# A change to a kernel

A Trainium2 kernel in raw Bass. Each change is traced through the code before it is run; then its result is given, and at the end why.

## The inputs

From the reference program:

~~~python
kernel_name = 'mk_gnn_preln_d4_gnn_r32_772ee2'
~~~

The reference program's inputs, by name, type and shape:

~~~text
x: float32 [3125, 96]
src: int32 [53125]
dst: int32 [53125]
edge_attr_4: float32 [53125, 4]
L0_gnn_W_in: float32 [96, 96]
L0_gnn_b_in: float32 [96]
L0_gnn_gcn_W: float32 [3, 96, 96]
L0_gnn_gcn_b: float32 [3, 96]
L0_gnn_W_out: float32 [96, 96]
L0_gnn_b_out: float32 [96]
L1_gnn_W_node: float32 [96, 96]
L1_gnn_b_node: float32 [96]
L1_gnn_g_node: float32 [96]
L1_gnn_beta_node: float32 [96]
L1_gnn_W_edge: float32 [4, 96]
L1_gnn_b_edge: float32 [96]
L1_gnn_g_edge: float32 [96]
L1_gnn_beta_edge: float32 [96]
L1_gnn_W_msg: float32 [288, 96]
L1_gnn_b_msg: float32 [96]
L1_gnn_g_msg: float32 [96]
L1_gnn_beta_msg: float32 [96]
L2_gnn_W: float32 [96, 96]
L2_gnn_att_src: float32 [96]
L2_gnn_att_dst: float32 [96]
L2_gnn_bias: float32 [96]
L3_gnn_Wl: float32 [96, 96]
L3_gnn_bl: float32 [96]
L3_gnn_Wr: float32 [96, 96]
L3_gnn_gamma: float32 [96]
L3_gnn_beta: float32 [96]
~~~

## The kernel

This version passes the check below. Parts that the changes do not touch are left out, as marked.

~~~python
import concourse.bass as bass
import numpy as np
from concourse import mybir
from contextlib import ExitStack
DT = mybir.dt
ALU = mybir.AluOpType
ACT = mybir.ActivationFunctionType
AX = mybir.AxisListType
N, E, D, DE = 3125, 53125, 96, 4
P = 125
B = N // P
T = E // P
W = 20
NWIN = -(-N // W)
NPAD = N + 1
U = 12
S = -(-(T + NWIN - 1) // U) * U
BANKS = 6
PER_WAIT = 4
REGS = U + U // PER_WAIT
HOTS = 16
RC, RR = 5, T // 5
ROUND = 12582912.0
G = 5
NG = B // G
STAT_GROUPS = [(i * 2000, 4, 500) for i in range(26)] + [(52000, 3, 375)]
STAT_AT = {l * 7 * B + 8 + 16 * i: 9 * l + i for l in range(3) for i in range(9)}
PB = [(b * 500, min(500, N - b * 500)) for b in range(7)]
DST = PB[-1:] + PB[:-1]
NCH = T // G
# ... lines 31 to 38 stand in the diff
BN_EPS = 1e-5
WEIGHT_BOUND = 1.0e30
STEPS = [(k, i) for k in range(len(DST)) for i in range(B)]
LEAD = 8
SLOTS = 6
ESLOTS = 3
NEG_SLOPE, SOFTMAX_EPS = 0.2, 1e-16
EXPONENT = 0x7F800000
LN_SCALE = 4096.0
def build_program(nc, x, dst_tiles, src_tiles, dst_lanes, dst_runs, src_runs, src_last_steps, edge_attr_T, weights_T,
                  weights_msg_edge, edge_W, edge_cols, bias_rows, out):
    fp32, fp16, bf16, i32, i16, u32 = DT.float32, DT.float16, DT.bfloat16, DT.int32, DT.int16, DT.uint32
    ctx = ExitStack()
    with ctx:
        def sb(name, shape, dt):
            return ctx.enter_context(nc.sbuf_tensor(name, shape, dt))
        def sem(name):
            return ctx.enter_context(nc.semaphore(name))
        def carver(region):
            at = [0]
            def take(lanes, words):
                piece = region[0:lanes, at[0]:at[0] + words]
                at[0] += words
                assert at[0] <= region.shape[1], at[0]
                return piece
# ... lines 64 to 68 left out
        CT_dram = nc.dram_tensor("lent_counts", [P, B - LENT, N], fp16).ap()
        F_runs = F_dram.rearrange("(p j) c -> p j c", p=P)
        S_runs = S_dram.rearrange("(p j) c -> p j c", p=P)
        CT = sb("counts_T", [P, B, NPAD], fp16)
        CT_words = CT[:, :, :].rearrange("p b n -> p (b n)").bitcast(fp32)
        NWORDS = B * NPAD // 2
        CT_own = [CT[:, :, :].rearrange("p b n -> p (b n)")[:, 0:(B - 1) * (NPAD + P)].rearrange("p (b w) -> p b w", b=B - 1)[:, :, 0:P],
# ... lines 76 to 78 left out
        AR = sb("arena", [128, 9125], fp32)
# ... lines 80 to 84 left out
        node_id = sb("node_id", [P, B], fp32)
# ... lines 86 to 89 left out
        row_of = sb("row_of", [P, 2, B], i32)
        bn_rows = sb("bn_rows", [P, 2, D], fp32)
        W3 = sb("W3", [D, D], fp32)
        eW = sb("eW", [96 + DE + 1, D], fp32)
# ... lines 94 to 96 left out
        take = carver(CT_words[:, NWORDS - SETUP:NWORDS])
        rows = take(1, 8 * T).rearrange("p (r t) -> p r t", r=8)
        rows_i = take(1, 2 * T).bitcast(i32).rearrange("p (r t) -> p r t", r=2)
        cols = take(RR, 3 * RC).rearrange("p (r c) -> p r c", r=3)
        e_dst = take(RR, RC * P).bitcast(i32)
        e_src = take(RR, RC * P).bitcast(i32)
        f_q, f_r = take(RR, RC * P), take(RR, RC * P)
        sel = take(RR, RC * S // 2).bitcast(fp16).rearrange("p (c s) -> p c s", c=RC)
        sel_a = take(RR, S // 2).bitcast(fp16)
        tq = take(RR, 4 * RC * P // 2 ).bitcast(fp16).rearrange("p (q c i) -> p q c i", q=4, c=RC)
        wrow = take(P, S)
        trow = take(P, S)
        take = carver(AR)
# ... lines 110 to 112 left out
        slot_table = take(1, S // U * REGS).bitcast(i32).rearrange("p (g r) -> p g r", r=REGS)
        steps_upto = take(1, 2 * P).bitcast(i32)
# ... lines 115 to 117 left out
        run_ring = take(P, 2 * T).bitcast(i32).rearrange("p (r t) -> p r t", r=2)
        node_edge, counted = take(P, 2 * B), take(P, 2 * B)
        run_last = take(P, 1).bitcast(i32)
        ones_b = take(P, 1).bitcast(bf16)[:, 0:1]
        wlast, wdiv = below_words[0:1, 0:S], below_words[0:1, S:2 * S]
        wsign = [below_words[0:P, 2 * S:3 * S], below_words[0:P, 4 * S:5 * S]]
        iota_w = below_words[:, 3 * S:3 * S + B * W // 2].bitcast(i16)
        upto_col = counted[:, 2 * B - 2:2 * B]
        hotsL = below_words[:, 3 * S + B * W // 2:3 * S + B * W // 2 + HOTS * 64]
        onehotL = hotsL.bitcast(bf16).rearrange("p (r k) -> p r k", r=HOTS)[:, :, 0:P]
        X_words = X[:, :, :].rearrange("p b c -> p (b c)")
        onehotR = [half[:, r * (B * W // 2):(r + 1) * (B * W // 2)].bitcast(fp16) for half in (hotsR, X_words) for r in range(HOTS // 2)]
        def hot(s):
            return (s - (S - HOTS // 2)) % HOTS
        iota_n = X[:, :, :].rearrange("p b c -> p (b c)").bitcast(i16)[:, 0:3126]
        take = carver(AR)
        take(P, 4 * G * P)
        squares = take(P, G * P)
        SO, Dr = (take(P, 2 * G * D).rearrange("p (s k c) -> p s k c", s=2, k=G) for _ in range(2))
        same = take(P, T)
        QB = take(P, 2 * G * D).rearrange("p (s k c) -> p s k c", s=2, k=G)
        take(P, 4 * G)
        Z = take(P, 4 * G * D).rearrange("p (s k c) -> p s k c", s=4, k=G)
        dst_last = take(P, 1).bitcast(i32)
# ... lines 142 to 148 stand in the diff
                                               *range(5150, 5150 + 10 * P, P)]]
# ... lines 150 to 164 stand in the diff
        acc = take(P, 500)
        att = take(P, SLOTS * 500).rearrange("p (s n) -> p s n", s=SLOTS)
        dst_rows = take(P, 4 * 500).rearrange("p (s r n) -> p s r n", s=2, r=2)
        OX = take(P, 4 * D).rearrange("p (c d) -> p c d", c=4)
        outF = take(D + 1, 500)
        a_src_abs, a_src_lin, a_src_key = take(P, B), take(P, B), take(P, B)
        ends = take(P, 2)
        span, inv_span = take(P, 1), take(P, 1)
        cmax, dst_lin, dst_abs = (take(P, B) for _ in range(3))
        deg = sb("deg", [P, B], fp32)
        valid = sb("valid", [P, B], fp32)
        a_src, a_dst = valid[:, :], dinv[:, :]
        dst_first = sb("dst_first", [P, 1], i32)
        H = AR[0:P, 0:2400].rearrange("p (b c) -> p b c", c=D)
        SPL = AR[0:P, 2400:4800].bitcast(fp16).rearrange("p (s b c) -> p s b c", s=2, c=D)
        take = carver(AR[:, 4800:6000])
        top_spread = take(P, P)
        maxima = take(P, len(PB))
        top, half_scale, unscale = take(P, 1), take(P, 1), take(P, 1)
        dinv_unscaled = take(P, B)
        spare = take(P, 2 * 500)
        attr = spare[0:96 + DE + 1, :].rearrange("p (s w) -> p s w", s=2)
        tcol = spare[0:D, 0:D + 1]
        Y = AR[0:P, 2400:4800].rearrange("p (b c) -> p b c", c=D)
        TB = AR[0:D + 1, 6000:9125]
        TMP = [AR[0:P, 6000 + n0:6000 + n0 + nn // P * D].rearrange("p (b c) -> p b c", c=D) for n0, nn in PB]
        PS = ctx.enter_context(nc.psum_tensor("PS", [128, 4096], fp32))
# ... lines 192 to 199 left out
        gathered = PS[0:D, 3072:3572]
        slots = [PS[0:P, 512 * k:512 * k + B * W] for k in range(BANKS)]
        PSO = [PS[0:D + 1, 512 * k:512 * k + 512] for k in range(2)]
        EXPS = [PS[0:P, 512 * k:512 * k + 512] for k in range(2, 5)]
        side = PS[0:P, 2560:3072]
        lin_row, abs_row = PS[0:P, 3072:3584], PS[0:P, 3584:4096]
        PSA = lin_row.rearrange("p (c n) -> p c n", c=4)
        outT = abs_row.rearrange("p (c n) -> p c n", c=4)
        att_w = sem("att_w")
        ends_ready, ends_psum = sem("ends_ready"), sem("ends_psum")
        att_cols, max_step, acc_T, terms_ready, row_psum, row_sbuf = (
            sem("att_cols"), sem("max_step"), sem("acc_T"), sem("terms_ready"), sem("row_psum"), sem("row_sbuf"))
        abs_done, att_added, exp_done, w_done, att_psum = (
            sem("abs_done"), sem("att_added"), sem("exp_done"), sem("w_done"), sem("att_psum"))
        out_sbuf, out_T, out_read = sem("out_sbuf"), sem("out_T"), sem("out_read")
        ox_ready, tanh_done = sem("ox_ready"), sem("tanh_done")
        d_zero = [sem(f"d_zero{k}") for k in range(5)]
        zeros_set = sem("zeros_set")
        ct_done, ct_stored, ct_back = sem("ct_done"), sem("ct_stored"), sem("ct_back")
        split_p, src_loaded, src_read = sem("split_p"), sem("src_loaded"), sem("src_read")
        last_rows = sem("last_rows")
        src_hots, src_hots_used, by_pe_ready, y_free = (
            sem("src_hots"), sem("src_hots_used"), sem("by_pe_ready"), sem("y_free"))
        attr_ones, sq_read, sq_total = sem("attr_ones"), sem("sq_read"), sem("sq_total")
# ... lines 224 to 231 stand in the diff
        pq_ready, p_stored, q_stored, q_first, d_scattered = (
            sem("pq_ready"), sem("p_stored"), sem("q_stored"), sem("q_first"), sem("d_scattered"))
        pre_psum, pre_relu, src_in, z_ready, q_step, s_step, y_done, sq_done, sq_summed, rpart_psum = (
            sem("pre_psum"), sem("pre_relu"), sem("src_in"), sem("z_ready"), sem("q_step"), sem("s_step"), sem("y_done"),
            sem("sq_done"), sem("sq_summed"), sem("rpart_psum"))
        last_idx, last_here, tails_hot, lanes_iota = sem("last_idx"), sem("last_here"), sem("tails_hot"), sem("lanes_iota")
        ld_dst, ld_last, node_part_done, layer_done = sem("ld_dst"), sem("ld_last"), sem("node_part_done"), sem("layer_done")
        def reach(eng, s, v):
            if not isinstance(v, int) or v > 0:
                eng.wait_ge(s, v)
        def chunks(eng, body):
            for c in range(5):
                body(0, c)
            with eng.Fori(0, (NCH - 9) // 4) as it:
                for c in range(5, 9):
                    body(it, c)
            for c in range(5, 9):
                body((NCH - 9) // 4, c)
        def ring(it, c, n):
            return c % n, it * (4 // n) + c // n
        def gathers_upto(it, c):
            slot, used = ring(it, c, 4)
            if isinstance(it, int) and it == 0 and c < BY_PE:
                return 16 * G * (used + 1)
            return used * (16 * (G - 1)) + 16 * (G - 1) + (32 if slot == 0 else 16)
        def share_at(it, c):
# ... lines 258 to 263 stand in the diff
        pool_consts = sem("pool_consts")
        dve_chain = sem("dve_chain")
        step_rows, step_cols, tile_tables, step_tables, step_tables_used = (
            sem("step_rows"), sem("step_cols"), sem("tile_tables"), sem("step_tables"), sem("step_tables_used"))
        runs_below, runs_below_sum, run_rows_known, runs_counted = (
            sem("runs_below"), sem("runs_below_sum"), sem("run_rows_known"), sem("runs_counted"))
        run_rows_here = [sem(f"run_rows_here{k}") for k in range(2)]
        upto_cols, win_tables, win_iota, hots_zero = sem("upto_cols"), sem("win_tables"), sem("win_iota"), sem("hots_zero")
        onehots, step_counts, window_out, slot_free = sem("onehots"), sem("step_counts"), sem("window_out"), sem("slot_free")
        h_ready, hT_psum, hT_sbuf = sem("h_ready"), sem("hT_psum"), sem("hT_sbuf")
        prod_psum, prod_used = sem("prod_psum"), sem("prod_used")
        top_ready = sem("top_ready")
        split_ready, agg_psum, agg_sbuf = sem("split_ready"), sem("agg_psum"), sem("agg_sbuf")
        var_ready, std_ready = sem("var_ready"), sem("std_ready")
        y_ready, bn_sum = sem("y_ready"), sem("bn_sum")
        tb_ones = sem("tb_ones")
        out_ready, stored = sem("out_ready"), sem("stored")
        block = ctx.enter_context(nc.Block())
        @block.sync
        def _(sp):
            sp.dma_start(rows_i[:, 0, :], dst_lanes[0:1, :]).then_inc(ld_rows, 16)
            sp.dma_start(rows_i[:, 1, :], dst_lanes[P - 1:P, :]).then_inc(ld_rows, 16)
            sp.dma_start(e_dst.rearrange("p (c i) -> p c i", c=RC), dst_tiles.rearrange("(c r) i -> r c i", c=RC)).then_inc(ld_edges, 16)
            sp.dma_start(e_src.rearrange("p (c i) -> p c i", c=RC), src_tiles.rearrange("(c r) i -> r c i", c=RC)).then_inc(ld_edges, 16)
            with nc.allow_non_contiguous_dma(reason="the last dst of each run"):
                sp.dma_start(run_last, dst_runs[:, T - 1:T]).then_inc(ld_edges, 16)
# ... lines 290 to 295 left out
            for t in range(4):
                sp.dma_start(eW[32 * t:32 * t + DE + 1, :], edge_W).then_inc(ld_e, 16)
# ... lines 298 to 300 left out
            sp.dma_start(X[:, :, :], x.rearrange("(b p) c -> p b c", p=P)).then_inc(ld_x, 16)
            sp.wait_ge(zeros_set, 1)
            sp.wait_ge(attr_ones, 1)
            sp.wait_ge(ct_done, 1)
            sp.dma_start(CT_dram, CT_lent).then_inc(ct_stored, 16)
            for i, (e0, tiles, n) in enumerate(STAT_GROUPS):
                if i >= 2:
                    sp.wait_ge(stat_pre, 4 * (i - 1))
                for t in range(tiles):
                    sp.dma_start(attr[32 * t:32 * t + DE, i % 2, 0:n], edge_attr_T[:, e0 + t * n:e0 + t * n + n]).then_inc(ld_attr[i % 2], 16)
                if i < ZERO_GROUPS:
                    for t in range(5):
                        reach(sp, d_zero[t], 16 * i)
                        w0 = (5 * i + t) * ZW
                        sp.dma_start(F_dram.rearrange("(p j) c -> p (j c)", p=P)[:, w0:w0 + ZW], zeros[:, :]).then_inc(d_zero[t], 16)
            sp.wait_ge(layer_done, 1)
            for k in range(3):
                sp.dma_start(WT[0:D, k, :], weights_T[8 + k]).then_inc(ld_w, 16)
            sp.dma_start(WT[D:D + 1, 0:3, :], bias_rows[8:11].rearrange("(o k) c -> o k c", o=1)).then_inc(ld_w, 16)
            for k in range(4):
                sp.dma_start(ROWS[:, k, :], bias_rows[14 + k:15 + k, :].to_broadcast([P, D])).then_inc(ld_p, 16)
            sp.dma_start(dst_sb, dst_runs).then_inc(ld_dst, 16)
            sp.wait_ge(pq_ready, 1)
# ... lines 324 to 344 stand in the diff
                    with nc.allow_non_contiguous_dma(reason="the last dst of each run"):
                        sp.dma_start(dst_last, dst_runs[:, T - 1:T]).then_inc(ld_last, 16)
                reach(sp, z_ready, i - 1)
                sp.dma_start(Dr[:, slot, :, :], F_runs[:, bass.ds(i * G, G), :]).then_inc(ld_d[slot], 16)
            def store(it, c):
                i = it * 4 + c
                sp.wait_ge(s_step, i * G + G)
                sp.dma_start(S_runs[:, bass.ds(i * G, G), :], SO[:, c % 2, :, :]).then_inc(st_s[c % 2], 16)
            def load_src(g):
# ... lines 354 to 373 stand in the diff
            sp.wait_ge(layer_done, 2)
            for k, row in enumerate((18, 19, 20, 9)):
                sp.dma_start(ROWS[:, k, :], bias_rows[row:row + 1, :].to_broadcast([P, D])).then_inc(ld_p, 16)
            sp.wait_ge(layer_done, 3)
            for k in range(2):
                sp.dma_start(ROWS[:, k, :], bias_rows[21 + k:22 + k, :].to_broadcast([P, D])).then_inc(ld_p, 16)
            for g in range(NG):
                sp.wait_ge(out_ready, g + 1)
                sp.dma_start(out.rearrange("(b p) c -> p b c", p=P)[:, G * g:G * g + G, :], X[:, G * g:G * g + G, :]
                             ).then_inc(stored, 16)
            sp.wait_ge(stored, 16 * NG)
        @block.gpsimd
        def _(pool):
            pool.iota(iota_s, pattern=[[1, S]], base=0, channel_multiplier=0).then_inc(pool_consts, 1)
            pool.iota(iota_n, pattern=[[1, 3126]], base=0, channel_multiplier=0).then_inc(pool_consts, 1)
            pool.iota(node_id[:, :], pattern=[[P, B]], base=0, channel_multiplier=1,
                      allow_small_or_imprecise_dtypes=True).then_inc(pool_consts, 1)
            pool.memset(ident[:, :], 0.0).then_inc(pool_consts, 1)
            pool.memset(ones[:, :], 1.0).then_inc(pool_consts, 1)
            pool.memset(ones_b, 1.0).then_inc(pool_consts, 1)
            pool.wait_ge(pool_consts, 6)
            pool.affine_select(out=ident[:, :], in_=ident[:, :], compare_op=ALU.not_equal, fill=1.0,
# ... lines 396 to 403 left out
            pool.iota(iota_w, pattern=[[1, B * W]], base=0, channel_multiplier=0).then_inc(win_iota, 1)
            pool.wait_ge(run_rows_known, 1)
            pool.memset(zeros[:, :], 0.0).then_inc(zeros_set, 1)
            pool.wait_ge(win_tables, 2)
            for q in range(2):
                for b in range(B):
                    n = q * B + b
                    if n >= 2:
                        pool.wait_ge(runs_counted, n - 1)
                    pool.indirect_dma_start(out=run_ring[:, n % 2, :], out_offset=None, in_=dst_runs,
                                            in_offset=bass.IndirectOffsetOnAxis(ap=row_of[:, q, b:b + 1].bitcast(u32), axis=0)
                                            ).then_inc(run_rows_here[n % 2], 16)
            pool.wait_ge(pq_ready, 1)
            for k in range(5):
                pool.wait_ge(d_zero[k], 16 * ZERO_GROUPS)
            for b in range(B):
                pool.indirect_dma_start(out=F_dram, out_offset=bass.IndirectOffsetOnAxis(ap=row_of[:, 0, b:b + 1].bitcast(u32), axis=0),
                                        in_=H[:, b, :], in_offset=None, bounds_check=E - 1, oob_is_err=False
                                        ).then_inc(d_scattered, 16)
            pool.wait_ge(q_stored, 16)
            pool.wait_ge(q_step, 1)
            pool.indirect_dma_start(out=QB[:, 0, 0, :], out_offset=None, in_=Q_dram,
# ... lines 426 to 439 stand in the diff
                      allow_small_or_imprecise_dtypes=True).then_inc(lanes_iota, 1)
            for k in range(2):
                pool.wait_ge(st_s[k], 16 * (NCH // 2 + (k == 0)))
            pool.wait_ge(last_idx, 1)
            for b in range(B):
                pool.indirect_dma_start(out=H[:, b, :], out_offset=None, in_=S_dram,
                                        in_offset=bass.IndirectOffsetOnAxis(ap=row_of[:, 1, b:b + 1].bitcast(u32), axis=0)
                                        ).then_inc(last_here, 16)
            for j, (k, i) in enumerate(STEPS):
                nn = DST[k][1]
                v = att[:, j % SLOTS, 0:nn]
                if i == 0:
                    pool.wait_ge(row_sbuf, 2 * k + 2)
                pool.wait_ge(abs_done, j + 1)
                pool.tensor_tensor(v, v, dst_rows[:, k % 2, 0, 0:nn], ALU.add).then_inc(att_added, 1)
        @block.vector
        def _(dve):
            chain = [0]
            def link(ins):
                chain[0] += 1
                ins.then_inc(dve_chain, 1)
                dve.wait_ge(dve_chain, chain[0])
# ... lines 462 to 467 left out
            floor_div(r_w1[:, T - 1:T], rows_i[:, 1, T - 1:T], W)
            link(dve.tensor_tensor(r_d[:, 0:T - 1], r_w0[:, 1:T], r_w0[:, 0:T - 1], ALU.subtract))
            link(dve.tensor_tensor(r_d[:, T - 1:T], r_w1[:, T - 1:T], r_w0[:, T - 1:T], ALU.subtract))
# ... lines 471 to 474 left out
            link(dve.tensor_tensor(r_o, r_o, iota_s[0:1, 0:T], ALU.add))
            link(dve.memset(r_next, 30000.0))
            link(dve.tensor_copy(r_next[:, 0:T - 1], r_o[:, 1:T]))
# ... lines 478 to 501 left out
            link(dve.tensor_scalar(node_edge[:, 0:B], node_id[:, :], 0.5, None, ALU.add))
            link(dve.tensor_scalar(node_edge[:, B:2 * B], node_id[:, :], 0.5, None, ALU.subtract))
# ... lines 504 to 526 left out
            for s in range(S):
# ... lines 528 to 530 left out
                dve.tensor_scalar(onehotL[:, r, :], iota_w[:, 0:P], keyL[:, s:s + 1], None, ALU.is_equal)
                dve.tensor_scalar(onehotR[r], iota_w[:, :], keyR[:, s:s + 1], None, ALU.is_equal).then_inc(onehots, 1)
            dve.wait_ge(runs_counted, 2 * B)
            link(dve.tensor_scalar(counted, counted, 0.5, 0.5 * T, ALU.mult, ALU.add))
            link(dve.scalar_tensor_tensor(upto_pos[:, :, :], upto_pos[:, :, :], float(T),
# ... lines 536 to 582 left out
            def find_scale():
# ... lines 584 to 590 left out
                link(dve.tensor_scalar(top.bitcast(i32), top.bitcast(i32), EXPONENT, None, ALU.bitwise_and))
# ... lines 592 to 595 left out
            def split(scale, scaled_first):
                reach(dve, agg_psum, len(PB) * n_split[0])
# ... lines 598 to 663 left out
            def relu_to_y(bl, ps, g):
                dve.tensor_scalar(NF[:, bl, :], ps, 0.0, None, ALU.max).then_inc(prod_used, 1)
# ... lines 666 to 692 left out
            dve.memset(ea, 1.0).then_inc(ea_ones, 1)
            dve.wait_ge(ld_dst, 16)
            link(dve.tensor_copy(dst_first[:, :], dst_sb[:, 0:1]))
            dve.tensor_tensor(same[:, 1:T], dst_sb[:, 1:T], dst_sb[:, 0:T - 1], ALU.is_equal).then_inc(q_step, 1)
# ... lines 697 to 702 left out
            floor_div(lnm[:, :], upto_pos[:, 0, :], T)
            link(dve.tensor_scalar(lnm[:, :], lnm[:, :], -float(T), None, ALU.mult))
# ... lines 705 to 709 left out
            dve.engine_nop().then_inc(pq_ready, 1)
            products(copy_to(Y))
            dve.engine_nop().then_inc(pq_ready, 1)
# ... lines 713 to 715 left out
            dve.engine_nop().then_inc(pq_ready, 1)
            dve.wait_ge(prod_psum, n_prod[0] + 1)
            dve.tensor_reduce(top, PO[n_prod[0] % 2][0:P, 0, 0:P], AX.X, ALU.max).then_inc(prod_used, 1)
            n_prod[0] += 1
            dve.wait_ge(prod_used, n_prod[0])
            link(dve.tensor_scalar(top, top, 1.0e-30, None, ALU.max))
            link(dve.tensor_scalar(top.bitcast(i32), top.bitcast(i32), EXPONENT, None, ALU.bitwise_and))
            link(dve.tensor_scalar(p_scales[:, 1:2], top, 2.0 ** -14, None, ALU.mult))
            link(dve.reciprocal(p_scales[:, 0:1], p_scales[:, 1:2]))
            link(dve.tensor_scalar(PH[:, 0, :, :], Y, p_scales[:, 0:1], None, ALU.mult))
            link(dve.scalar_tensor_tensor(PH[:, 1, :, :], Y, p_scales[:, 0:1], PH[:, 0, :, :], ALU.mult, ALU.subtract))
            dve.engine_nop().then_inc(split_p, 1)
            dve.wait_ge(ld_p, 16 * 8)
            dve.wait_ge(p_stored, 16)
            def squares_summed():
                dve.wait_ge(std_ready, n_chain[0] + 1)
                dve.engine_nop().then_inc(y_free, 1)
            batch_norm(NF, Y, ROWS[:, 0:1, :], ROWS[:, 1:2, :],
                       use=lambda bl: link(dve.tensor_tensor(X[:, bl, :], X[:, bl, :], NF[:, bl, :], ALU.add)),
                       then=squares_summed)
            dve.engine_nop().then_inc(node_part_done, 1)
            def hots_of(g, q):
# ... lines 738 to 748 stand in the diff
                    dve.wait_ge(q_first, 16)
                    return
                prev = QB[:, slot, k - 1, :] if k else QB[:, 1 - slot, G - 1, :]
                dve.wait_ge(q_step, i * G + k)
                dve.scalar_tensor_tensor(QB[:, slot, k, :], prev, same[:, bass.ds(i * G + k, 1)], Dr[:, slot, k, :],
                                         ALU.mult, ALU.add).then_inc(q_step, 1)
            def step_s(it, c, k):
                (slot, used), i, y = ring(it, c, 2), it * 4 + c, Z[:, c % 4, k, :]
                if k == 0:
                    dve.wait_ge(y_done, i + 1)
                    reach(dve, st_s[slot], used * 16)
                if isinstance(i, int) and i + k == 0:
                    dve.tensor_copy(SO[:, 0, 0, :], y).then_inc(s_step, 1)
                    return
                prev = SO[:, slot, k - 1, :] if k else SO[:, 1 - slot, G - 1, :]
                dve.wait_ge(s_step, i * G + k)
                dve.scalar_tensor_tensor(SO[:, slot, k, :], prev, same[:, bass.ds(i * G + k, 1)], y,
                                         ALU.mult, ALU.add).then_inc(s_step, 1)
            def add_squares(it, c):
                i = it * 4 + c
                dve.wait_ge(sq_done, i + 1)
                if isinstance(i, int) and i == 0:
# ... lines 771 to 774 left out
            def edge_step(it, c):
                (slot, used), i, z = ring(it, c, 4), it * 4 + c, Z[:, c % 4, :, :]
# ... lines 777 to 780 left out
                if isinstance(i, int) and i < BY_PE:
                    dve.wait_ge(rows_here[slot], gathers_upto(it, c))
                    dve.tensor_tensor(z, psR[c % 2], z, ALU.add).then_inc(src_in, 1)
                else:
                    dve.tensor_copy(z[:, G - 1, :], psR[c % 2][:, G - 1, :]).then_inc(last_rows, 1)
                    dve.wait_ge(rows_here[slot], gathers_upto(it, c))
                    dve.tensor_tensor(z[:, 0:G - 1, :], psR[c % 2][:, 0:G - 1, :], z[:, 0:G - 1, :], ALU.add).then_inc(src_in, 1)
                    dve.wait_ge(last_rows, i - (BY_PE - 1))
                dve.wait_ge(ld_d[c % 2], ring(it, c, 2)[1] * 16 + 16)
# ... lines 790 to 799 left out
            for k in range(G):
                step_s((NCH - 9) // 4, 8, k)
            add_squares((NCH - 9) // 4, 8)
            mean, scale = bn_rows[:, 0, :], bn_rows[:, 1, :]
            dve.wait_ge(s_step, T)
# ... lines 805 to 809 left out
            link(dve.tensor_scalar(lnv[:, :], node_id[:, :], node_id[:, 0:1], None, ALU.subtract))
            link(dve.tensor_scalar(lnv[:, :], lnv[:, :], lnm[:, 0:1], -1.0, ALU.subtract, ALU.mult))
            dve.wait_ge(st_s[1], 16 * (NCH // 2))
            for b in range(B):
                dve.tensor_scalar(tail_hot[b], iota_f, lnv[:, b:b + 1], None, ALU.is_equal).then_inc(tails_hot, 1)
# ... lines 815 to 865 left out
            def greatest(j):
# ... lines 867 to 869 left out
                reach(dve, max_step, j)
# ... lines 871 to 873 left out
                if i == B - 1:
                    reach(dve, acc_T, k)
# ... lines 876 to 946 left out
        def _(pe):
# ... lines 948 to 980 left out
            for g in range(S // U):
                _, regs = nc.values_load_multi_w_load_instructions(
                    slot_table[0:1, g, :], engines=[mybir.EngineType.PE], min_val=0, max_val=512 * (BANKS - 1),
                    skip_runtime_bounds_check_because="remainders by the number of banks, times a bank, and windows clamped to the last")
                for j in range(U):
# ... lines 986 to 990 left out
                    pe.matmul(PS[0:P, bass.ds(regs[j], B * W)], onehotL[:, hot(s), :], onehotR[hot(s)], start=False, stop=True,
# ... lines 992 to 1019 left out
            def feature_matmuls(i):
                _, tiles, n = STAT_GROUPS[i]
                pe.wait_ge(ld_attr[i % 2], 64 * (i // 2) + 16 * tiles)
                reach(pe, stat_sums, i)
                for t in range(tiles):
                    pe.matmul(psF[t][:, 0:n], eW[32 * t:32 * t + DE + 1, :], attr[32 * t:32 * t + DE + 1, i % 2, 0:n],
                              start=True, stop=True).then_inc(stat_pre, 1)
            def edge_sums(w, layer=None):
                done = len(PB) * n_agg[0]
                n_agg[0] += 1
                def src_block(k, b, first=False, final=False):
                    n0, nn = PB[k]
                    for s in range(2):
                        last = pe.matmul(PS[0:D, 512 * (k % 2):512 * (k % 2) + nn],
                                         SPL[:, s, b, :] if isinstance(b, int) else SPL[:, s, bass.ds(b, 1), :].rearrange("p o c -> p (o c)"),
                                         CT[:, b, n0:n0 + nn] if isinstance(b, int) else CT[:, bass.ds(b, 1), n0:n0 + nn].rearrange("p o n -> p (o n)"),
                                         start=first and s == 0, stop=final and s == 1)
                    return last
                def product(k):
                    n0, nn = PB[k]
                    pe.wait_ge(agg_sbuf, done + k + 1)
                    reach(pe, prod_used, n_prod[0] - 1)
# ... lines 1042 to 1046 left out
                for k in range(len(PB)):
                    reach(pe, agg_sbuf, done + k - 1)
# ... lines 1049 to 1065 left out
            for l in range(3):
                pe.wait_ge(top_ready, l + 1)
                reach(pe, prod_used, n_prod[0] - 1)
                pe.matmul(POA[n_prod[0] % 2][0:P, 0, 0:P], top_spread, ident[:, :], start=True, stop=True).then_inc(prod_psum, 1)
                n_prod[0] += 1
                edge_sums(1 + l, l)
            transposes()
            pe.wait_ge(stat_sums, len(STAT_GROUPS))
            products(4, D)
            pe.wait_ge(edge_const, 1)
            pe.matmul(PS[0:D + 1, 0:D], tcol, W3[:, :], start=True, stop=True).then_inc(edge_const_psum, 1)
            transposes(grouped=True)
            pe.wait_ge(tb_ones, 2)
            products(7, D + 1)
            products(6, D)
            products(5, D + 1)
            pe.wait_ge(top_ready, 4)
            pe.wait_ge(prod_used, n_prod[0] - 1)
            pe.matmul(PO[n_prod[0] % 2][0:P, 0, 0:P], top_spread, ident[:, :], start=True, stop=True).then_inc(prod_psum, 1)
            n_prod[0] += 1
            n_bn = [0]
            def sums_over_lanes(*rows):
                for r in rows:
                    n_bn[0] += 1
                    pe.wait_ge(y_ready, n_bn[0])
                    pe.matmul(PS[0:P, 0:D], ones[:, :], bn_rows[:, r, :], start=True, stop=True).then_inc(bn_sum, 1)
# ... lines 1092 to 1098 stand in the diff
                    last = pe.matmul(psE[:, k, :], eW[0:DE + 1, :], ea[:, slot, k * P:(k + 1) * P], start=True, stop=True)
                last.then_inc(pre_psum, 1)
            def edge_step(it, c):
                i = it * 4 + c
                pe.wait_ge(pre_relu, i + 1)
                reach(pe, src_in, i - 1)
                joined = not isinstance(i, int) or i >= BY_PE
                for k in range(G):
                    last = pe.matmul(psR[c % 2][:, k, :], RE[:, c % 2, k * P:(k + 1) * P], W3[:, :],
                                     start=True, stop=not (joined and k == G - 1))
                if joined:
                    pe.wait_ge(by_pe_ready, it + 1)
                    last = pe.matmul(psR[c % 2][:, G - 1, :], by_pe[:, (c - BY_PE) * P:(c - BY_PE + 1) * P], ident[0:D, 0:D],
                                     start=False, stop=True)
                last.then_inc(rpart_psum, 1)
                if before(it, c + 1):
                    pre(it, c + 1)
                share = share_at(it, c)
                if share is not None:
                    gather_share(*share)
            def gather_share(g, q):
                if q == 0:
                    pe.wait_ge(split_p, 1)
# ... lines 1122 to 1129 stand in the diff
            pe.wait_ge(sq_summed, NCH)
            pe.matmul(msg_sq, ones[:, :], sq_acc, start=True, stop=True).then_inc(sq_total, 1)
            pe.wait_ge(s_step, T)
            pe.wait_ge(sq_read, 1)
            for g in range(NG):
                pe.wait_ge(tails_hot, G * (g + 1))
                if g >= 2:
                    pe.wait_ge(prod_used, n_prod[0] - 1)
                for k in range(G):
                    last = pe.matmul(PO[n_prod[0] % 2][0:P, k, 0:D], tail_hot[g * G + k], SO[:, 0, G - 1, :], start=True, stop=True)
                last.then_inc(prod_psum, 1)
                n_prod[0] += 1
            sums_over_lanes(0)
            transposes(grouped=True)
            pe.wait_ge(ld_w, 208)
            pe.wait_ge(att_w, 1)
            products(0, D, more=ecols[:, 0:2])
            pe.wait_ge(prod_used, n_prod[0])
            def transposed_max(k):
                pe.wait_ge(max_step, B * (k + 1))
                reach(pe, row_sbuf, 2 * k)
                for c in range(DST[k][1] // P):
                    last = pe.transpose(PSA[:, c, 0:P], acc[:, c * P:(c + 1) * P], ident[:, :])
# ... lines 1153 to 1155 left out
            def dst_terms_rows(k):
                n0, nn = DST[k]
                reach(pe, out_read, k - 1)
# ... lines 1159 to 1163 left out
            def out_transposed(k):
                pe.wait_ge(out_sbuf, k + 1)
                reach(pe, row_sbuf, 2 * min(k + 2, len(DST)))
# ... lines 1167 to 1175 left out
            for j, (k, i) in enumerate(STEPS):
                nn = DST[k][1]
                if i == 0:
                    reach(pe, out_sbuf, k - 1)
# ... lines 1180 to 1195 left out
        def _(act):
# ... lines 1197 to 1211 left out
            def feature_sums(i):
                _, tiles, n = STAT_GROUPS[i]
# ... lines 1214 to 1244 left out
            for w in range(NWIN):
                if w % 8 == 0:
                    n = min(8, NWIN - 1 - w)
                    _, upto = nc.values_load_multi_w_load_instructions(
# ... lines 1249 to 1279 left out
            def features(it, c):
                i = it * 4 + c
                act.wait_ge(pre_psum, i + 1)
                reach(act, rpart_psum, i - 1)
                act.activation(RE[:, c % 2, :].rearrange("p (k n) -> p k n", k=G), psE, ACT.Relu).then_inc(pre_relu, 1)
            def edge_step(it, c):
                i, y = it * 4 + c, Z[:, c % 4, :, :].rearrange("p k c -> p (k c)")
                if before(it, c + 1):
                    features(it, c + 1)
                share = share_at(it, c)
                if share is not None and share[1] == 3:
                    g = share[0]
                    act.wait_ge(src_hots_used, g * B + B)
                    act.wait_ge(rpart_psum, i + 1)
                    act.activation(by_pe, gathered, ACT.Copy, scale=p_scales[0:D, 1:2]).then_inc(by_pe_ready, 1)
# ... lines 1295 to 1297 left out
                reach(act, sq_summed, i)
# ... lines 1299 to 1306 left out
            def rows_to_sbuf(k):
                nn = DST[k][1]
                reach(act, att_added, B * (k - 1))
# ... lines 1310 to 1312 left out
            def magnitudes(j):
# ... lines 1314 to 1317 left out
                reach(act, att_psum, j + 1 - SLOTS)
                act.activation(att[:, j % SLOTS, 0:nn], dst_rows[:, k % 2, 1, 0:nn], ACT.Abs, bias=a_src_abs[:, i:i + 1]
                               ).then_inc(abs_done, 1)
            def exponent(j):
# ... lines 1322 to 1324 left out
                reach(act, w_done, j + 1 - ESLOTS)
                act.activation(EXPS[j % ESLOTS][:, 0:nn], att[:, j % SLOTS, 0:nn], ACT.Exp, bias=a_src_lin[:, i:i + 1]
                               ).then_inc(exp_done, 1)
            def out_to_sbuf(k):
                nn = DST[k][1]
                act.wait_ge(att_psum, B * (k + 1))
                reach(act, out_T, k)
# ... lines 1332 to 1346 left out
                if k and i == 7:
                    out_to_sbuf(k - 1)
                if k and i == 13:
                    tanh_of(k - 1)
            out_to_sbuf(len(DST) - 1)
            tanh_of(len(DST) - 1)
            root(lnv[:, :])
            transposes()
            n_prod[0] += NG
            agg_out()
            n_prod[0] += len(PB)
            root(bn_rows[:, 1:2, :])
def layout(i):
    def c(a):
        return np.ascontiguousarray(a)
    zeros = np.zeros(D, np.float32)
    gcn = "L0_gnn_gcn_"
    weights = [i["L0_gnn_W_in"].T, *(i[gcn + "W"][k].T for k in range(3)), i["L0_gnn_W_out"].T, i["L1_gnn_W_node"],
               i["L1_gnn_W_msg"][0:D], i["L1_gnn_W_msg"][D:2 * D], i["L2_gnn_W"], i["L3_gnn_Wr"].T, i["L3_gnn_Wl"].T]
    rows = [i["L0_gnn_b_in"], zeros, zeros, zeros, i["L0_gnn_b_out"], i["L1_gnn_b_node"], zeros, i["L1_gnn_b_msg"],
            zeros, i["L3_gnn_bl"], zeros, *i[gcn + "b"],
            *(i["L1_gnn_" + k] for k in ("g_node", "beta_node", "g_msg", "beta_msg")),
            *(i["L2_gnn_" + k] for k in ("att_src", "att_dst", "bias")), i["L3_gnn_gamma"], i["L3_gnn_beta"]]
# ... lines 1370 to 1376 stand in the diff
                edge_cols=c(np.stack([i["L1_gnn_g_edge"], i["L1_gnn_beta_edge"]], 1)), bias_rows=c(np.stack(rows)))
def kernel(**inputs):
    import concourse.bacc as bacc
    from concourse.bass_utils import run_bass_kernel_spmd
    arrays = layout({name: np.asarray(a) for name, a in inputs.items()})
    nc = bacc.Bacc("TRN2", target_bir_lowering=False, num_devices=1)
    tensors = {name: nc.dram_tensor(name, a.shape, mybir.dt.from_np(a.dtype), kind="ExternalInput").ap()
               for name, a in arrays.items()}
    out = nc.dram_tensor("out", (N, D), mybir.dt.float32, kind="ExternalOutput").ap()
    build_program(nc, **tensors, out=out)
    return run_bass_kernel_spmd(nc, [arrays], core_ids=[0]).results[0]["out"]
~~~

## The check

Each version is built for the chip and then run in the instruction-level simulator with its race detector on. The run must end, and the outputs must be finite and agree with the reference within bounds. A version can fail by a data race, a semaphore race, a deadlock, NaN or inf, wrong values, a read of memory that it has not written, or a refusal by the build. The simulator fills memory that was never written with NaN and refuses most reads of bytes that still belong to an earlier tile.

## Change 1, to the kernel above

~~~diff
--- before.py
+++ after.py
@@ -31,8 +31,8 @@
 BY_PE = 5
 GROUPS = (NCH - BY_PE) // 4
 SHARES = ((0, 7), (7, 13), (13, 19), (19, B))
-HOT_RING = 5
-LENT = 20
+HOT_SLOTS = 14
+LENT = 19
 ZW = 340
 ZERO_GROUPS = T * D // ZW // 5
 LN_EPS = 1e-5
@@ -142,7 +142,6 @@
         iota_f = squares[:, 500:500 + P]
         Y2 = squares[:, 0:G * D]
         sq_acc = take(P, G * D)
-        src_idx = take(P, 4 * G).bitcast(i32).rearrange("p (s k) -> p s k", s=4)
         msq = same[:, 0:D]
         dst_sb = QB[:, :, :, :].rearrange("p s k c -> p (s k c)")[:, 0:T].bitcast(i32)
         tail_hot = [AR[0:P, w:w + P] for w in [*range(2400, 2400 + 4 * P, P), *range(3605, 3605 + 11 * P, P),
@@ -150,15 +149,15 @@
         TAILS = AR[0:P, 6450:8850].rearrange("p (b c) -> p b c", c=D)
         CT_lent = CT[:, LENT:B, 0:N]
         take = carver(CT_words[:, LENT * NPAD // 2:])
-        ea = take(DE + 1, 2 * G * P).rearrange("p (s w) -> p s w", s=2)
+        ea = take(DE + 1, 4 * G * P).rearrange("p (s w) -> p s w", s=4)
         RE = take(D, 2 * G * P).rearrange("p (s w) -> p s w", s=2)
         PH = take(P, B * D).bitcast(fp16).rearrange("p (s b c) -> p s b c", s=2, c=D)
-        node_words = CT_words[:, LENT * NPAD // 2 + 4 * G * P + B * D:][:, 0:B * D]
-        src_hot = take(P, HOT_RING * 250).bitcast(fp16).rearrange("p (r n) -> p r n", r=HOT_RING)
+        src_idx = take(P, T).bitcast(i32)
+        NF = CT_words[:, NWORDS - B * D:].rearrange("p (b c) -> p b c", c=D)
+        by_pe = take(D, 500)
         src_32 = take(P, 500).bitcast(i32)
         src_16 = take(P, 250).bitcast(i16)
-        by_pe = take(D, 500)
-        NF = node_words.rearrange("p (b c) -> p b c", c=D)
+        src_hot = [w.bitcast(fp16) for w in [AR[0:P, 250 * r:250 * r + 250] for r in range(HOT_SLOTS - 4)] + [take(P, 250) for _ in range(4)]]
         p_scales = sb("p_scales", [P, 2], fp32)
         take = carver(AR)
         HS = take(P, B * (D + 1)).rearrange("p (b c) -> p b c", b=B)
@@ -224,8 +223,8 @@
         ld_attr = [sem(f"ld_attr{k}") for k in range(2)]
         ea_ones, stat_pre, feat_here, stat_sums = sem("ea_ones"), sem("stat_pre"), sem("feat_here"), sem("stat_sums")
         edge_shift, edge_const, edge_const_psum, ld_e = sem("edge_shift"), sem("edge_const"), sem("edge_const_psum"), sem("ld_e")
-        ld_ea = [sem(f"ld_ea{k}") for k in range(2)]
-        ld_idx = [sem(f"ld_idx{k}") for k in range(4)]
+        ld_ea = [sem(f"ld_ea{k}") for k in range(4)]
+        ld_idx = sem("ld_idx")
         ld_d = [sem(f"ld_d{k}") for k in range(2)]
         st_s = [sem(f"st_s{k}") for k in range(2)]
         rows_here = [sem(f"rows_here{k}") for k in range(4)]
@@ -258,6 +257,8 @@
             if isinstance(it, int):
                 return (0, c - 1) if it == 0 and 1 <= c < BY_PE else None
             return it + 1, c - BY_PE
+        def hot_slot(q, b):
+            return b - SHARES[q][0] + q % 2 * (HOT_SLOTS // 2)
         def before(it, c, end=NCH):
             return not isinstance(it, int) or 4 * it + c < end
         ld_edges, ld_rows, ld_w, ld_x, ld_p = sem("ld_edges"), sem("ld_rows"), sem("ld_w"), sem("ld_x"), sem("ld_p")
@@ -324,21 +325,14 @@
             sp.dma_start(Q_dram.rearrange("(b p) c -> p b c", p=P), H).then_inc(q_stored, 16)
             sp.wait_ge(pq_ready, 2)
             sp.dma_start(P_dram.rearrange("(b p) c -> p b c", p=P), Y).then_inc(p_stored, 16)
-            def load_idx(it, c):
-                slot, used = ring(it, c, 4)
-                i = it * 4 + c
-                if not (isinstance(i, int) and i < 4):
-                    sp.wait_ge(rows_here[slot], gathers_upto(it, c - 4) if isinstance(i, int) and i < 2 * BY_PE else
-                               gathers_upto(it, c) - 16 * (G - 1))
-                sp.dma_start(src_idx[:, slot, :], src_runs[:, bass.ds((it * 4 + c) * G, G)]).then_inc(ld_idx[slot], 16)
-            sp.wait_ge(pq_ready, 3)
-            for c in range(4):
-                load_idx(0, c)
             sp.wait_ge(ea_ones, 1)
-            def load_attr_and_dst(it, c):
+            sp.dma_start(src_idx, src_runs).then_inc(ld_idx, 16)
+            def load_attr(it, c):
+                (slot, used), i = ring(it, c, 4), it * 4 + c
+                reach(sp, pre_psum, i - 3)
+                sp.dma_start(ea[0:DE, slot, :], edge_attr_T[:, bass.ds(i * (G * P), G * P)]).then_inc(ld_ea[slot], 16)
+            def load_dst(it, c):
                 slot, i = c % 2, it * 4 + c
-                reach(sp, pre_psum, i - 1)
-                sp.dma_start(ea[0:DE, slot, :], edge_attr_T[:, bass.ds(i * (G * P), G * P)]).then_inc(ld_ea[slot], 16)
                 if isinstance(i, int) and i == 0:
                     sp.wait_ge(y_free, 1)
                     sp.wait_ge(d_scattered, 16 * B)
@@ -354,20 +348,25 @@
                 reach(sp, src_read, g)
                 sp.dma_start(src_32, src_last_steps[:, bass.ds(g * (4 * P) + BY_PE * P, 4 * P)].to_broadcast([P, 4 * P])).then_inc(src_loaded, 16)
             def traffic(it, c):
-                if not isinstance(it, int) and c == BY_PE:
-                    load_src(it + 1)
-                if c and before(it, c + 3):
-                    load_idx(it, c + 3)
+                if before(it, c + 3):
+                    load_attr(it, c + 3)
                 if before(it, c + 1):
-                    load_attr_and_dst(it, c + 1)
+                    load_dst(it, c + 1)
+                if c == BY_PE + 2 and not isinstance(it, int):
+                    load_src(it + 2)
+                if c == BY_PE - 1:
+                    load_src(1)
                 if c >= 2:
                     store(it, c - 2)
-            load_attr_and_dst(0, 0)
+            for c in range(3):
+                load_attr(0, c)
+            load_dst(0, 0)
             sp.wait_ge(node_part_done, 1)
             load_src(0)
             chunks(sp, traffic)
             store((NCH - 9) // 4, 7)
             store((NCH - 9) // 4, 8)
+            sp.wait_ge(src_loaded, 16 * (GROUPS + 1))
             sp.wait_ge(src_hots_used, GROUPS * B)
             sp.wait_ge(rpart_psum, NCH)
             sp.dma_start(CT_lent, CT_dram).then_inc(ct_back, 16)
@@ -426,14 +425,14 @@
                                     in_offset=bass.IndirectOffsetOnAxis(ap=dst_first[:, :].bitcast(u32), axis=0)).then_inc(q_first, 16)
             pool.wait_ge(p_stored, 16)
             pool.wait_ge(pq_ready, 3)
+            pool.wait_ge(ld_idx, 16)
             for i in range(NCH):
-                slot, used = i % 4, i // 4
-                pool.wait_ge(ld_idx[slot], used * 16 + 16)
+                slot = i % 4
                 reach(pool, s_step, (i - 3) * G)
                 reach(pool, sq_done, i - 3)
                 for k in range(G if i < BY_PE else G - 1):
                     pool.indirect_dma_start(out=Z[:, slot, k, :], out_offset=None, in_=P_dram,
-                                            in_offset=bass.IndirectOffsetOnAxis(ap=src_idx[:, slot, k:k + 1].bitcast(u32), axis=0)
+                                            in_offset=bass.IndirectOffsetOnAxis(ap=src_idx[:, i * G + k:i * G + k + 1].bitcast(u32), axis=0)
                                             ).then_inc(rows_here[slot], 16)
             pool.wait_ge(sq_summed, NCH)
             pool.iota(iota_f, pattern=[[1, P]], base=0, channel_multiplier=0,
@@ -738,11 +737,14 @@
                 if q == 0:
                     dve.wait_ge(src_loaded, g * 16 + 16)
                     reach(dve, src_hots, g * B)
+                    if isinstance(g, int):
+                        dve.wait_ge(d_scattered, 16 * B)
                     dve.tensor_copy(src_16, src_32).then_inc(src_read, 1)
                     dve.wait_ge(src_read, g + 1)
-                for b in range(*SHARES[q]):
-                    reach(dve, src_hots_used, g * B + (b + 1 - HOT_RING))
-                    dve.tensor_scalar(src_hot[:, b % HOT_RING, :], src_16, node_id[:, b:b + 1], None, ALU.is_equal).then_inc(src_hots, 1)
+                b0, b1 = SHARES[q]
+                reach(dve, src_hots_used, g * B + (SHARES[q - 1][0] if q else SHARES[3][0] - B))
+                for b in range(b0, b1):
+                    dve.tensor_scalar(src_hot[hot_slot(q, b)], src_16, node_id[:, b:b + 1], None, ALU.is_equal).then_inc(src_hots, 1)
             def step_q(it, c, k):
                 slot, i = c % 2, it * 4 + c
                 if isinstance(i, int) and i + k == 0:
@@ -1092,7 +1094,7 @@
             sums_over_lanes(0, 1)
             pe.wait_ge(prod_used, n_prod[0])
             def pre(it, c):
-                (slot, used), i = ring(it, c, 2), it * 4 + c
+                (slot, used), i = ring(it, c, 4), it * 4 + c
                 pe.wait_ge(ld_ea[slot], used * 16 + 16)
                 reach(pe, pre_relu, i)
                 for k in range(G):
@@ -1122,8 +1124,8 @@
                     reach(pe, by_pe_ready, g)
                 for b in range(*SHARES[q]):
                     pe.wait_ge(src_hots, g * B + (b + 1))
-                    pe.matmul(gathered, PH[:, 0, b, :], src_hot[:, b % HOT_RING, :], start=b == 0, stop=False)
-                    pe.matmul(gathered, PH[:, 1, b, :], src_hot[:, b % HOT_RING, :], start=False, stop=b == B - 1).then_inc(src_hots_used, 1)
+                    pe.matmul(gathered, PH[:, 0, b, :], src_hot[hot_slot(q, b)], start=b == 0, stop=False)
+                    pe.matmul(gathered, PH[:, 1, b, :], src_hot[hot_slot(q, b)], start=False, stop=b == B - 1).then_inc(src_hots_used, 1)
             pe.wait_ge(y_free, 1)
             pre(0, 0)
             chunks(pe, edge_step)
@@ -1370,7 +1372,7 @@
     return dict(x=c(i["x"]), dst_tiles=c(i["dst"].reshape(T, P)), src_tiles=c(i["src"].reshape(T, P)),
                 dst_lanes=c(i["dst"].reshape(T, P).T), dst_runs=c(i["dst"].reshape(P, T)),
                 src_runs=c(i["src"].reshape(P, T)),
-                src_last_steps=c(i["src"].reshape(P, T).T[G - 1::G].reshape(1, NCH * P)),
+                src_last_steps=c(i["src"].reshape(P, T).T[G - 1::G].reshape(1, NCH * P)[:, np.r_[0:NCH * P, 0:4 * P]]),
                 edge_attr_T=c(i["edge_attr_4"].reshape(P, T, DE).transpose(2, 1, 0).reshape(DE, E)),
                 weights_T=c(np.stack(weights)), weights_msg_edge=c(i["L1_gnn_W_msg"][2 * D:]),
                 edge_W=c(np.concatenate([i["L1_gnn_W_edge"], i["L1_gnn_b_edge"][None]])),
~~~

### Trace

1. Hunks in order.
- Constants: `HOT_SLOTS = 14` replaces the ring of 5. `LENT` goes from 20 to 19.
- `src_idx` leaves the AR carver.
- The lent part of CT is carved anew: `ea` has 4 slots, `src_idx` is [P, T], `NF` is the tail. `src_hot` becomes a list of ten AR pieces and four CT pieces.
- Semaphores: `ld_ea` becomes four, `ld_idx` one.
- `hot_slot` is new.
- sp: one index load, `load_attr` three chunks ahead, `load_dst`, moved `load_src` calls, a wait on `src_loaded`.
- pool: reads columns of the whole `src_idx`.
- dve: `d_scattered` wait, one reuse wait per share.
- pe: ring of 4 for `ea`, new hot slots.
- layout: `src_last_steps` grows by 500 columns.

2. Space. NWORDS = 25*3126/2 = 39075. The carve starts at 19*1563 = 29697, leaving 9378 words. Relative offsets: ea 0..2500, RE ..3750, PH ..6150, src_idx ..6575, by_pe ..7075, src_32 ..7575, src_16 ..7825, four hots ..8825. This fits. NF starts at 36675, which is 6978 relative, and ends at 9378. It overlaps only by_pe's tail, src_32, src_16 and the four hots. PH and src_idx are clear of it.

3. Is NF dead when its overlaps are written? `load_src(0)` follows `sp.wait_ge(node_part_done, 1)`, which DVE raises after the linked reads of `NF` in `use`. src_16 and the hots are DVE writes after that on the same engine, behind `link`. by_pe is written by ACT after `src_hots_used`, later still. Ordered.

4. Lent store and restore. `CT_dram` is [P, 6, N] and `CT_lent` is `CT[:, 19:25, 0:N]`, so the shapes agree. The pad column is not restored, but the matmul slices `n0:n0+nn` end at 3125. The `ct_stored` wait is in left-out lines. The old `ea` memset already wrote a lent block, so that wait must precede `ea_ones`, and the src_idx DMA stands behind `sp.wait_ge(ea_ones, 1)`. The GCN reads of block 19 precede DVE's arrival there too, since DVE drains the products of each aggregate.

5. Hot slots. Shares are 7, 6, 6, 6. q=0 uses slots 0..6, q=1 uses 7..12, q=2 uses 0..5, q=3 uses 7..12, and slot 13 is idle. Reuse waits on `src_hots_used`:
- q=0: g*B-6 = (g-1)B+19. The previous q=2 ends at 19, and slot 6 was freed by the previous q=0.
- q=1: g*B, so the previous q=3 is finished.
- q=2: g*B+7, so q=0 is finished.
- q=3: g*B+13, so q=1 is finished.
For g=0 the first two are not positive and `reach` skips them. The counts come from the second matmul of each pair; the Trainium skill (TensorE) states that matmuls complete in program order, so the first has finished reading as well.

6. Do slots 0..9 in AR 0..2500 meet live data? `H` is 0..2400 and `Y` starts at 2400, so slot 9 (2250..2500) touches both. H has two DMA readers: the F scatter and the Q store. The scatter is closed by the new `dve.wait_ge(d_scattered, 16 * B)`. The Q store is a separate DMA, counted on `q_stored`. Follow the pool: `pool.wait_ge(q_stored, 16)` comes before every P_dram gather, and DVE's `edge_step(0, 0)` waits on `rows_here[0]`, raised by those gathers. `share_at` gives the first hots at c=1, after chunk 0. The Q read is therefore ordered. Y was stored (`p_stored`), and its batch-norm use ended at `y_free` on DVE.

7. Other users of AR 0..2500 in the phase: the carver skips `4 * G * P` = 2500 words and `squares` begins at 2500, so Y2 and iota_f stay outside. Afterwards pool gathers into `H` after `st_s` counts 43 and 42 stores. Those need s_step of chunk 84, hence src_in and rpart_psum of 84, later than every hot matmul on PE. `tail_hot[0]` at 2400..2525 overlaps slot 9; DVE writes it after `dve.wait_ge(s_step, T)`, the same chain.

8. ea ring. Trip n calls load_attr(n+3), which waits pre_psum n, so pre(n-1), the last reader of slot (n+3)%4, is finished. Trip 0 loads chunk 3 with a wait of 0, into a fresh slot. Middle, it=3, c=6: i=21, slot 1, used 5; `pre` waits ld_ea[1] at 96, six loads (1, 5, 9, 13, 17, 21). Last: it=19, c=5 loads 84, and `before` stops the rest. One load per slot semaphore is in flight. Row DE is set by the memset of all four slots before `ea_ones`.

9. load_src. g=0 comes before the loop, g=1 at c=4, g=it+2 at c=7 for it=0..18, giving 2..20. Group 20 reads columns 10625..11125; the padded row has 10625+500 = 11125, exactly within. The load of g waits src_read g. At it=18 that is 20, supplied by DVE's group 19 at c=5 of that trip. No later sp command is needed for it: Dr of c=5 was loaded at c=8 of the trip before, and src_32 of group 19 in that trip too. There is no cycle. DVE's wait at 16g+16 cannot be met by load g+1, which waits for src_read g+1.

10. The unread load 20 writes `src_32`, whose bytes `ct_back` rewrites. `sp.wait_ge(src_loaded, 16 * (GROUPS + 1))` = 336 matches 21 loads. Other lent readers: ea, RE, PH and by_pe by rpart_psum 85; src_16 and hots by src_hots_used 500; the src_idx reads are done because the last store waited s_step 425, hence all rows_here.

11. src_idx. Pool waits ld_idx 16 and pq_ready 3, then reads column i*5+k, up to 84*5+3 = 423, within 425. The removed `pq_ready` 3 wait on sp guarded the old AR place. Of the following sp loads, ea needs only ea_ones, and Dr waits y_free and d_scattered. The removed rows_here waits only recycled index slots. Z reuse still has s_step and sq_done in pool.

12. Progress. sp's load_dst(n+1) waits z_ready n, unaffected by the later attr waits. DVE's share waits reach back to shares PE handles at least two chunks earlier. PE's own `src_hots` wait follows its rpart increment, so DVE can reach the share. DVE's edge_step is partly left out, so the exact place of `hots_of` is unseen; neither side of the chunk produces a cycle.

13. Operands: the hots remain fp16 [P, 500] in SBUF for VectorE and TensorE at 4-byte starts; by_pe stays fp32. Semaphore count falls by one.

14. Weighing: no fault found. The riskiest new access is the hot write over H in AR, closed by `dve.wait_ge(d_scattered, 16 * B)` together with pool's `q_stored` wait seen through `rows_here`. Residual risk lies in the left-out lines around CT and DVE's edge_step. The forecast is that the version passes.

Verdict before the run: it passes the check (chance of passing: 84 in 100).

### Result

The version passed the check. It also gave the right result on a Trainium2 chip.

## Why change 1 passed

A near version failed with a semaphore race:

~~~text
SemaphoreRace: The program ends on core 0 but no engine of the core is ordered after these semaphore increments. Wait for each on core 0 before the program ends (a plain Pool drain also waits for Pool's own DMAs):
  semaphore $129 src_loaded: SP (I-595) (incremented it to 336)
~~~

From that version to this one:

~~~diff
--- before.py
+++ after.py
@@ -367,4 +367,5 @@
             store((NCH - 9) // 4, 7)
             store((NCH - 9) // 4, 8)
+            sp.wait_ge(src_loaded, 16 * (GROUPS + 1))
             sp.wait_ge(src_hots_used, GROUPS * B)
             sp.wait_ge(rpart_psum, NCH)
~~~

The prefetch of `src_32` now runs one group too far. `load_src(0)`, `load_src(1)` and `load_src(it + 2)` for it = 0..18 make 21 loads, groups 0..20. DVE consumes only groups 0..19, whose last wait is `src_loaded` at 19*16+16 = 320.

The padded `src_last_steps` keeps load 20 in bounds: columns 10625 to 11125. Nothing reads the result, so only `sp.wait_ge(src_loaded, 16 * (GROUPS + 1))`, 336, waits for its increment.

The near version lacks exactly that line. The message names `src_loaded` "incremented it to 336" and says that no engine is ordered after it. That rule, to wait for each of these increments before the program ends, comes from the message.

The same line also orders load 20 before `sp.dma_start(CT_lent, CT_dram)`, which rewrites the bytes that `src_32` borrows. The Trainium skill (DMA) says that a DMA's write is not ordered after an earlier DMA's write without the completion semaphore. That collision was not reported in any run.

The other reuses hold too. A share waits for `src_hots_used` up to the end of the share two back. Hots over `H` wait `d_scattered`, and the Q store is covered by pool's `q_stored` wait, seen through `rows_here`. `ea` waits `pre_psum` at i - 3.

The trace in hindsight. Step 10 decided it, with step 9: 21 loads, the unread group 20, and 336 matched to 16*21. It argued the overwrite by `ct_back`; the near run shows the unwaited final increment, closed by the same line. Step 14 ranked the hot write over `H` as riskiest instead.

Step 4 rested on a `ct_stored` wait in left-out lines, and step 12 on an unseen place of `hots_of`. The pass settles both doubts for this check, and the reported chip run gave the right result.

To carry over. When a prefetch is moved further ahead, count loads against consumers: a last load that nobody reads must still be known complete before its buffer is overwritten, and some engine must be ordered after its increment before the program ends.
